# A change to a kernel

A Trainium2 kernel in raw Bass. Each change is traced through the code before it is run; then its result is given, and at the end why.

## The inputs

From the reference program:

~~~python
kernel_name = 'mk_decoder_postln_d1_seqx_r4_3c1b0a'
~~~

The reference program's inputs, by name, type and shape:

~~~text
x: float32 [16, 256, 256]
ctx_1024: float32 [16, 256, 256]
L0_attn_Wq: float32 [256, 256]
L0_attn_bq: float32 [256]
L0_attn_Wk: float32 [256, 256]
L0_attn_bk: float32 [256]
L0_attn_Wv: float32 [256, 256]
L0_attn_bv: float32 [256]
L0_attn_Wo: float32 [256, 256]
L0_attn_bo: float32 [256]
L0_xattn_in_proj_w: float32 [768, 256]
L0_xattn_in_proj_b: float32 [768]
L0_xattn_out_proj_w: float32 [256, 256]
L0_xattn_out_proj_b: float32 [256]
L0_ffn_router_weight: float32 [32, 256]
L0_ffn_router_bias: float32 [32]
L0_ffn_gate_w: float32 [32, 128, 256]
L0_ffn_up_w: float32 [32, 128, 256]
L0_ffn_down_w: float32 [32, 256, 128]
L0_ffn_shared_gate_w: float32 [256, 256]
L0_ffn_shared_up_w: float32 [256, 256]
L0_ffn_shared_down_w: float32 [256, 256]
~~~

## The kernel

This version passes the check below. Parts that the changes do not touch are left out, as marked.

~~~python
import numpy as np
import concourse.bass as bass
from concourse import mybir
from contextlib import ExitStack
P = 128
D = 256
DK = D // P
S = 256
T = S // P
H, HD = 16, 16
CH = 64
NP = H // 2
E, EI = 32, 128
GRP, GE = 4, E // 4
TOPK, TOPG = 4, 2
SH = 256
ROUTE_SCALE = 2.5
LN_EPS = 1e-5
BIG = 1e30
RW = D + 2
UNROLL = 8
ROWS = 16
YS = 4
FT = 2
STEPS = 12
VW = 2 * 2 * HD
SEMAPHORES = (
    "a_gb", "a_hg", "a_k", "a_norm", "a_num", "a_pTa", "a_pTb", "a_pr", "a_prT", "a_q", "a_sc", "a_sha", "a_shb",
    "a_tanh", "a_v", "a_vo", "a_x1", "a_x1T", "a_x2", "a_x2T", "a_xbT", "a_yb", "a_z", "g_frs", "g_iota", "g_pow1",
    "g_pow2", "g_row", "g_rs1", "g_rs2", "g_xc", "g_xc2", "ld_base", "ld_cT", "ld_const", "ld_qk", "ld_vo", "ld_w",
# ... lines 31 to 39 stand in the diff
    n = nseq * S
    blocks = (n * TOPK + E * (P - 1)) // P
    return n, P + n, blocks
def constants(nseq):
    n, region, blocks = shapes(nseq)
    p = np.arange(P)
    table = -(-blocks // UNROLL) * UNROLL
    parts = [
        np.eye(P),
        (p[:, None] < p[None, :]),
        np.ones((P, P)),
        (p[:, None] // HD % 2 == np.arange(2)[None]),
        np.concatenate([((np.arange(38)[None] - 6) % 8 // 2 == 0) & (p[:, None] // CH == (a + np.arange(38)[None]) % 2)
                        for a in range(2)], axis=1),
        np.concatenate([p[:, None] == 32 * q + np.arange(P)[None] // HD for q in range(4)], axis=1),
        np.tile(np.arange(E) * region + P + 1.0, (P, 1)),
        (p[:, None] <= np.arange(E)[None]),
        np.tile(np.arange(table), (P, 1)),
        p[:, None],
        n * TOPK + np.arange(blocks)[None, :] * P + p[:, None],
    ]
    at, out = 0, {}
    for name, a in zip(("ident", "before", "ones", "headmask", "denmask", "spread", "region", "upto", "blockno", "part", "nowhere"), parts):
        out[name] = (at, a.shape[1])
        at += a.shape[1]
    return out, np.concatenate([a.astype(np.float32) for a in parts], axis=1)
def build(nc, d, out):
    F32, I32 = mybir.dt.float32, mybir.dt.int32
    ALU, ACT, AX = mybir.AluOpType, mybir.ActivationFunctionType, mybir.AxisListType
    nseq = d["x"].shape[0]
    N, REGION, BLOCKS = shapes(nseq)
    CC, _ = constants(nseq)
    TABLE = CC["blockno"][1]
    TILES = N // P
    routed = nc.dram_tensor("routed", (E * REGION, RW), F32).ap()
    y = nc.dram_tensor("y", (TOPK * N + BLOCKS * P, D), F32).ap()
    base = nc.dram_tensor("base", (N, D), F32).ap()
    ctx = ExitStack()
    with ctx:
        def sb(name, shape, dt=F32):
            return ctx.enter_context(nc.sbuf_tensor(f"{name}_tile", shape, dt))
        def sem(name):
            return ctx.enter_context(nc.semaphore(name))
        banks = ctx.enter_context(nc.psum_tensor("banks", [P, 8, 512], F32))
        bank = [banks[:, b, :] for b in range(8)]
# ... lines 85 to 97 left out
        w_flat = w_expert[:, :, :].rearrange("p e n -> p (e n)")
        w_attn = w_flat[:, E * 3 * D - DK * 4 * D:].rearrange("p (k j n) -> p k j n", k=DK, j=4)
        bo_rows = w_flat[0:1, DK * 3 * P:DK * 3 * P + 2 * D].rearrange("p (j n) -> p j n", j=2)
        rep = w_flat[:, 0:DK * 3 * P].rearrange("p (k j n) -> p k j n", k=DK, j=3)
# ... lines 102 to 157 left out
        ve2 = [sa(f"ve2{u}", [P, T]) for u in range(2)]
        rs2 = sa("rs2", [P, T])
        x2 = [sa(f"x2{u}", [P, T, D]) for u in range(2)]
        x2T = sa("x2T", [P, DK, S])
        hs = sa("hs", [P, DK, S])
        acc_sb = sa("acc_sb", [P, T, D])
        row = sa("row", [P, TOPK, T, RW])
        sc = sa("sc", [P, T, E])
        sfc = sa("sfc", [P, T, E])
        g8 = sa("g8", [P, T, GRP, 8])
        gs = sa("gs", [P, T, GRP + 6])
        gm = sa("gm", [P, T, 8])
        gv = sa("gv", [P, T, 8])
        gr = sa("gr", [P, T, GRP + 6])
        gsel = sa("gsel", [P, T, GRP])
        tmp = sa("tmp", [P, T, E + 4])
        em = sa("em", [P, T, 8])
        ev = sa("ev", [P, T, 8])
        er = sa("er", [P, T, E + 4])
        msel = sa("msel", [P, T, E])
        wsum = sa("wsum", [P, T])
        wraw = sa("wraw", [P, T, E])
        mine = sa("mine", [P, T, TOPK, E])
        key = sa("key", [P, T, E])
        slot = sa("slot", [P, T, 8])
        idx = sa("idx", [P, T, TOPK], I32)
        ctx_a.close()
        past = sb("past", [E, TABLE])
        tab = sb("tab", [1, 4, TABLE])
        tab_i = sb("tab_i", [1, 2, TABLE], I32)
        onehot = sb("onehot", [E, TABLE])
        away = sb("away", [P, BLOCKS], I32)
# ... lines 190 to 198 stand in the diff
        base_sb = sb("base_sb", [P, TILES, D])
        f4 = [w_flat[:, u * TOPK * FT * D:(u + 1) * TOPK * FT * D].rearrange("p (k t d) -> p k t d", k=TOPK, t=FT)
              for u in range(STEPS)]
        fst = [sb(f"fst{u}", [P, FT, 6]) for u in range(STEPS)]
        fag = [sb(f"fag{u}", [P, FT, 2]) for u in range(STEPS)]
        fve = [sb(f"fve{u}", [P, FT]) for u in range(STEPS)]
        frs = [sb(f"frs{u}", [P, FT]) for u in range(STEPS)]
        fnmr = [sb(f"fnmr{u}", [P, FT]) for u in range(STEPS)]
        SEM = {name: sem(name) for name in SEMAPHORES}
        def after(e, semaphore, value):
            if value > 0:
                e.wait_ge(semaphore, value)
        class Own:
            def __init__(self, e, name):
                self.e, self.name, self.n = e, name, 0
            def __call__(self, ins):
                self.n += 1
                ins.then_inc(SEM[self.name], 1)
                self.e.wait_ge(SEM[self.name], self.n)
        def number(turn, u):
            return turn * UNROLL + u
        def values(engine, row, n):
            _, v = nc.values_load_multi_w_load_instructions(
                tab_i[0:1, row, n:n + UNROLL], engines=[engine], min_val=0, max_val=(E * REGION - P, (E - 1) * 3 * D)[row],
                skip_runtime_bounds_check_because="the table is clamped to the experts and their regions for any counts")
            return {n + u: v[u] for u in range(UNROLL)}
        blk = ctx.enter_context(nc.Block())
        def live(i):
            return 0 <= i < nseq
        def transpose(e, o, i):
            return e.transpose(o, i, ident)
        def pe_setup(e):
# ... lines 231 to 241 left out
            e.wait_ge(SEM["v_rep"], 1)
# ... lines 243 to 258 left out
        def pe_z(e, i):
            e.wait_ge(SEM["ld_xT"], 16 * (i + 1))
            after(e, SEM["a_pTb"], i - 1)
            after(e, SEM["v_key"], i - 3)
            after(e, SEM["v_mx"], i)
# ... lines 264 to 268 left out
        def pe_vo(e, i):
# ... lines 270 to 273 left out
            after(e, SEM["v_o"], i - 1)
# ... lines 275 to 295 left out
        def pe_av1(e, i):
            e.wait_ge(SEM["a_prT"], i + 1)
            e.wait_ge(SEM["a_vo"], i + 1)
            after(e, SEM["v_shb"], i)
# ... lines 300 to 304 left out
        def pe_x1T(e, i):
            e.wait_ge(SEM["a_x1"], i + 1)
            after(e, SEM["v_ve1"], min(i + 1, nseq))
# ... lines 308 to 311 left out
        def pe_k(e, i):
            e.wait_ge(SEM["ld_cT"], 16 * (i + 1))
            after(e, SEM["v_shb"], i)
# ... lines 315 to 339 left out
        def pe_scores2(e, i):
# ... lines 341 to 345 left out
            after(e, SEM["v_hs"], i - 2)
# ... lines 347 to 356 left out
        def pe_pTa(e, i):
            e.wait_ge(SEM["a_sha"], i + 1)
            after(e, SEM["v_shb"], min(i + 1, nseq))
# ... lines 360 to 364 left out
        def pe_pTb(e, i):
# ... lines 366 to 368 left out
            after(e, SEM["v_key"], i - 2)
            after(e, SEM["v_mx"], min(i + 2, nseq))
# ... lines 371 to 403 left out
        def pe_spread(e, i):
            e.wait_ge(SEM["v_rden"], i + 1)
            after(e, SEM["v_rden"], min(i + 1, nseq))
# ... lines 407 to 414 left out
        def pe_out2(e, i):
            e.wait_ge(SEM["v_o"], i + 1)
            after(e, SEM["v_h1"], i - 1)
            after(e, SEM["v_ve2"], i)
# ... lines 419 to 423 left out
        def pe_x2T(e, i):
            e.wait_ge(SEM["a_x2"], i + 1)
            after(e, SEM["a_sc"], i)
            after(e, SEM["v_o"], min(i + 2, nseq))
# ... lines 428 to 441 left out
        def pe_gate(e, i):
            e.wait_ge(SEM["a_x2T"], i + 1)
            e.wait_ge(SEM["ld_w"], 16 * 3)
            after(e, SEM["v_h1"], i)
            after(e, SEM["v_ve2"], min(i + 2, nseq))
# ... lines 447 to 451 left out
        def pe_up(e, i):
# ... lines 453 to 455 left out
            after(e, SEM["v_hs"], i)
# ... lines 457 to 461 left out
        def pe_shared_out(e, i):
            e.wait_ge(SEM["v_hs"], i + 1)
            after(e, SEM["a_num"], min(i + 3, nseq))
            after(e, SEM["a_q"], min(i + 4, nseq))
            after(e, SEM["a_vo"], min(i + 5, nseq))
            after(e, SEM["v_acc"], i)
            for t in range(T):
                for k in range(DK):
                    m = e.matmul(bank[0][:, t * D:(t + 1) * D], hs[:, k, t * P:(t + 1) * P], w_shared_out[:, k, :],
                                 start=k == 0, stop=k == DK - 1)
            m.then_inc(SEM["p_shout"], 1)
        def pe_rank(e, i):
            e.wait_ge(SEM["v_msel"], i + 1)
            after(e, SEM["a_pTb"], min(i + 3, nseq))
            after(e, SEM["v_key"], i)
            f = lambda a: a[:, :, :].rearrange("p t x -> p (t x)")
            e.matmul(bank[1][:, 0:T * E], c("before"), f(msel), start=True, stop=False)
            m = e.matmul(bank[1][:, 0:T * E], c("ones"), f(macc), start=False, stop=True)
            m.then_inc(SEM["p_rank"], 1)
        def pe_tables(e):
            e.wait_ge(SEM["v_key"], nseq)
            e.wait_ge(SEM["v_acc"], nseq)
            e.matmul(bank[7][0:E, 0:1], macc[:, 0, :], c("ones")[:, 0:1], start=True, stop=True)\
                .then_inc(SEM["p_tab"], 1)
            e.wait_ge(SEM["v_nblk"], 1)
            e.matmul(bank[7][0:E, 1:2], c("upto", E), nblk[:, :], start=True, stop=True).then_inc(SEM["p_tab"], 1)
            e.wait_ge(SEM["v_onehot"], 1)
            e.matmul(bank[5][0:1, 0:TABLE], counts[:, :], onehot[:, :], start=True, stop=True)
            e.matmul(bank[6][0:1, 0:TABLE], c("ones", E)[:, 0:1], past[:, :], start=True, stop=True)
            e.matmul(bank[6][0:1, TABLE:2 * TABLE], nblk[:, :], past[:, :], start=True, stop=True)\
                .then_inc(SEM["p_tab"], 1)
            e.wait_ge(SEM["v_adr"], 1)
            e.matmul(bank[5][:, 0:BLOCKS], c("ones", 1), tab[:, 3, 0:BLOCKS], start=True, stop=True)\
                .then_inc(SEM["p_tab"], 1)
# ... lines 496 to 510 stand in the diff
                                 xbT[u % 2][:, k * P:(k + 1) * P], start=k == 0, stop=k == DK - 1)
            m.then_inc(SEM["p_gu"], 1)
# ... lines 513 to 520 stand in the diff
            return a.rearrange("p t d -> p (t d)")
        def part(g, k):
            return flat(f4[g % STEPS][:, k, 0:OUTS[g][1], :])
        def base_rows(g):
            j, n = OUTS[g]
            return flat(base_sb[:, j:j + n, :])
        def sum_rows(g):
            return bank[g % 8][:, 0:OUTS[g][1] * D]
        def sync_out(e):
            for a in range(YS):
                e.wait_ge(SEM[f"st_y{a}"], 16 * ((BLOCKS - 1 - a) // YS + 1))
            for g, (j, n) in enumerate(OUTS):
                u = g % STEPS
                after(e, SEM[f"st_out{u}"], 16 * (g // STEPS))
                e.dma_start(f4[u][:, :, 0:n, :],
                            y[0:TOPK * N, :].rearrange("(k p j) d -> p k j d", k=TOPK, p=P)[:, :, j:j + n, :])\
                    .then_inc(SEM[f"ld_f{u}"], 16)
        def pe_out(e):
            def bases(g):
                e.matmul(sum_rows(g), ident, base_rows(g), start=True, stop=False)
            e.wait_ge(SEM["ld_base"], 16)
            e.wait_ge(SEM["a_xbT"], BLOCKS)
            bases(0)
            bases(1)
            e.wait_ge(SEM["v_hb"], BLOCKS)
            bases(2)
            bases(3)
            bases(4)
            bases(5)
            e.wait_ge(SEM["a_yb"], BLOCKS)
            bases(6)
            bases(7)
            for g in range(len(OUTS)):
                e.wait_ge(SEM[f"ld_f{g % STEPS}"], 16 * (g // STEPS + 1))
                after(e, SEM["v_sum"], g - 7)
# ... lines 556 to 558 left out
        def vec_out(e, ch):
            def sums(g):
# ... lines 561 to 565 left out
                e.tensor_tensor(part(g, 3), sum_rows(g), part(g, 3), ALU.add).then_inc(SEM["v_sum"], 1)
                e.wait_ge(SEM["v_sum"], g + 1)
# ... lines 568 to 573 left out
                e.tensor_scalar(fve[u][:, 0:n], fag[u][:, 0:n, 1], LN_EPS, None, ALU.add).then_inc(SEM["v_fve"], 1)
            def means(g):
                u, n = g % STEPS, OUTS[g][1]
                e.wait_ge(SEM["g_frs"], g + 1)
                e.scalar_tensor_tensor(fnmr[u][:, 0:n], fag[u][:, 0:n, 0], -1.0, frs[u][:, 0:n], ALU.mult, ALU.mult)\
                    .then_inc(SEM["v_nmr"], 1)
# ... lines 580 to 584 left out
        def pool_out(e):
            for g, (j, n) in enumerate(OUTS):
                u = g % STEPS
                e.wait_ge(SEM["v_fve"], g + 1)
                e.tensor_tensor(frs[u][:, 0:n], fve[u][:, 0:n], fhalf[:, 0:n], ALU.pow).then_inc(SEM["g_frs"], 1)
        def act_out(e):
            for g, (j, n) in enumerate(OUTS):
                u = g % STEPS
                e.wait_ge(SEM["v_nmr"], g + 1)
                for t in range(n):
                    m = e.activation(f4[u][:, 0, t, :], f4[u][:, 3, t, :], ACT.Identity, scale=frs[u][:, t:t + 1],
# ... lines 596 to 603 left out
        def _(e):
            pe_setup(e)
            e.wait_ge(SEM["v_setup"], 1)
            for t in range(nseq + 5):
# ... lines 608 to 613 left out
                if live(t):
                    if t == 0:
                        e.wait_ge(SEM["v_setup"], 2)
# ... lines 617 to 635 left out
                if live(t):
                    if t == 0:
                        e.wait_ge(SEM["v_setup"], 3)
# ... lines 639 to 659 left out
            e.wait_ge(SEM["v_tab"], 1)
# ... lines 661 to 666 left out
            for n in range(BLOCKS):
                b, u = n // UNROLL, n % UNROLL
                left = BLOCKS - n
                if n % UNROLL == UNROLL // 2 and left > UNROLL // 2:
                    w.update(values(mybir.EngineType.PE, 1, n + UNROLL // 2))
                if left > 3:
                    pe_xbT(e, b, u + 3)
                if left > 2:
                    pe_gu(e, b, u + 2)
                pe_down(e, b, u, w.pop(n))
# ... lines 677 to 685 left out
        def act_k(e, i):
            e.wait_ge(SEM["p_k"], i + 1)
            e.wait_ge(SEM["v_bk"], 1)
            after(e, SEM["p_s2"], i)
            for k in range(DK):
                for hh in range(2):
                    places = slice(0, 4, 3) if hh == 0 else slice(1, 3)
                    m = e.activation(
                        kM[:, k, :, :, :].rearrange("p (t a) h c -> p t (a h) c", a=2)[:, :, places, :],
                        bank[2][:, k * S:(k + 1) * S].rearrange("p (t a c) -> p t a c", a=2, c=CH),
                        ACT.Identity, scale=c("headmask")[:, hh:hh + 1], bias=bk_masked[:, k, hh:hh + 1])
# ... lines 697 to 709 left out
        def act_vo(e, i):
            e.wait_ge(SEM["p_vo"], i + 1)
            e.wait_ge(SEM["v_r"], i + 1)
# ... lines 713 to 716 left out
        def act_tanh(e, i):
            e.wait_ge(SEM["p_s1"], i + 1)
            e.wait_ge(SEM["v_r"], i + 1)
            after(e, SEM["a_pr"], i)
            after(e, SEM["v_mx"], i)
            for t in range(T):
                e.activation(t12[:, 0, t, :], bank[1][:, t * S:(t + 1) * S], ACT.Tanh, scale=0.5, bias=r_half[:, t:t + 1])
                m = e.activation(t12[:, 1, t, :], bank[1][:, t * S:(t + 1) * S], ACT.Tanh, bias=r_sb[:, t:t + 1])
            m.then_inc(SEM["a_tanh"], 1)
        def act_pr(e, i):
            e.wait_ge(SEM["v_mx"], i + 1)
            after(e, SEM["p_prT"], i)
            after(e, SEM["v_ve1"], i)
            for t in range(T):
                m = e.activation(pr[:, t, :], t12[:, 0, t, :], ACT.Exp, scale=0.1, bias=nmx[:, t:t + 1],
# ... lines 732 to 753 left out
        def act_sha(e, i):
            e.wait_ge(SEM["v_sha"], i + 1)
            f = sha[:, :, :].rearrange("p j x -> p (j x)")
            e.activation(f, f, ACT.Exp, scale=HD ** -0.5).then_inc(SEM["a_sha"], 1)
        def act_shb(e, i):
            e.wait_ge(SEM["v_shb"], i + 1)
            f = shb[:, :, :].rearrange("p j x -> p (j x)")
            e.activation(f, f, ACT.Exp, scale=HD ** -0.5).then_inc(SEM["a_shb"], 1)
# ... lines 762 to 769 left out
        def act_num(e, i):
            e.wait_ge(SEM["p_av2"], i + 1)
            after(e, SEM["p_out2"], i)
            after(e, SEM["v_o"], i)
            copy(e, num[:, :, :].rearrange("p a b -> p (a b)"), bank[0][:, :], "a_num")
        def act_norm1(e, i):
            e.wait_ge(SEM["g_rs1"], i + 1)
            after(e, SEM["g_xc2"], i)
            after(e, SEM["p_x1T"], i)
            for t in range(T):
                m = e.activation(x1[:, t, :], xc[:, t, :], ACT.Identity, scale=rs1[:, t:t + 1],
                                 bias=nmr1[:, t:t + 1])
            m.then_inc(SEM["a_x1"], 1)
        def act_norm2(e, i):
            e.wait_ge(SEM["g_rs2"], i + 1)
            after(e, SEM["g_row"], i - 1)
            after(e, SEM["p_x2T"], i - 1)
            after(e, SEM["v_acc"], i - 1)
            for t in range(T):
                m = e.activation(x2[i % 2][:, t, :], xc2[i % 2][:, t, :], ACT.Identity, scale=rs2[:, t:t + 1],
                                 bias=nmr2[:, t:t + 1])
            m.then_inc(SEM["a_x2"], 1)
        def act_sc(e, i):
            e.wait_ge(SEM["p_router"], i + 1)
            after(e, SEM["v_msel"], i)
            after(e, SEM["v_route"], i)
            e.activation(sc[:, :, :].rearrange("p a b -> p (a b)"), bank[7][:, 0:T * E], ACT.Tanh, scale=0.5)\
                .then_inc(SEM["a_sc"], 1)
        def act_gates(e, i):
            e.wait_ge(SEM["p_sg"], i + 1)
            after(e, SEM["p_shout"], i)
            after(e, SEM["v_h1"], i)
            after(e, SEM["v_hs"], i)
            e.activation(hs[:, :, :].rearrange("p a b -> p (a b)"), bank[6][:, :], ACT.Tanh, scale=0.5)\
                .then_inc(SEM["a_hg"], 1)
# ... lines 805 to 817 stand in the diff
            after(e, SEM[f"st_y{n % YS}"], 16 * (n // YS))
            e.activation(yb[n % YS][:, :], bank[6 + u % 2][:, 0:D], ACT.Copy, scale=rowsb[n % ROWS][:, D:D + 1])\
                .then_inc(SEM["a_yb"], 1)
        @blk.scalar
        def _(e):
            e.wait_ge(SEM["v_setup"], 1)
            for t in range(nseq + 5):
                if live(t - 3):
                    act_x2T(e, t - 3)
                if live(t):
                    act_z(e, t)
                if live(t):
                    act_vo(e, t)
                if live(t):
                    act_tanh(e, t)
                if live(t - 1):
                    act_sha(e, t - 1)
                if live(t - 3):
                    act_sc(e, t - 3)
                if live(t - 1):
                    act_shb(e, t - 1)
                if live(t):
                    act_pr(e, t)
                if live(t - 3):
                    act_gates(e, t - 3)
                if live(t):
                    act_prT(e, t)
                if live(t - 1):
                    act_pTa(e, t - 1)
                if live(t - 1):
                    act_pTb(e, t - 1)
                if live(t):
                    act_k(e, t)
# ... lines 851 to 862 left out
            e.wait_ge(SEM["v_tab"], 1)
# ... lines 864 to 868 left out
            for n in range(BLOCKS):
                b, u = n // UNROLL, n % UNROLL
                left = BLOCKS - n
                if left > 3:
                    act_xbT(e, b, u + 3)
                if left > 2:
# ... lines 875 to 877 left out
        def vec_r(e, i, ch):
# ... lines 879 to 881 left out
            after(e, SEM["v_mx"], i)
# ... lines 883 to 886 left out
            e.tensor_scalar(r_half[:, :], r_sb[:, :], 0.5, None, ALU.mult)
            e.tensor_scalar(r_neg[:, :], r_sb[:, :], -1.0, None, ALU.mult).then_inc(SEM["v_r"], 1)
        def vec_th(e, i, ch):
# ... lines 890 to 896 left out
            ch(e.scalar_tensor_tensor(f(t1), f(t2), 1.5, f(t1), ALU.mult, ALU.add))
            ch(e.tensor_reduce(mx[:, :], t1, AX.X, ALU.max))
            e.tensor_scalar(nmx[:, :], mx[:, :], -0.1, None, ALU.mult).then_inc(SEM["v_mx"], 1)
        def stats(e, ch, stats, aggr, neg, ve, told, src):
# ... lines 901 to 906 left out
            e.tensor_scalar(neg[:, :], aggr[:, :, 0], -1.0, None, ALU.mult)
            e.tensor_scalar(ve[:, :], aggr[:, :, 1], LN_EPS, None, ALU.add).then_inc(SEM[told], 1)
        def vec_x1(e, i, ch):
# ... lines 910 to 915 left out
            for t in range(T):
                m = e.scalar_tensor_tensor(xc[:, t, :], bank[5][:, t * D:(t + 1) * D], den[:, t:t + 1],
                                           xc[:, t, :], ALU.mult, ALU.add)
            ch(m)
            stats(e, ch, st1, ag1, neg1, ve1, "v_ve1", xc)
        def vec_mxa(e, i, ch):
            e.wait_ge(SEM["p_s2"], i + 1)
            m = e.tensor_reduce(mxa[:, :, :], banks[:, 2:6, 0:4 * CH].rearrange("p j (a b) -> p j a b", b=CH), AX.X, ALU.max)
            m.then_inc(SEM["v_mxa"], 1)
        def vec_sha(e, i, ch):
            e.wait_ge(SEM["v_mxa"], i + 1)
# ... lines 927 to 933 left out
            m.then_inc(SEM["v_sha"], 1)
        def vec_mxb(e, i, ch):
            e.wait_ge(SEM["p_s2"], i + 1)
            m = e.tensor_reduce(mxb[i % 2][:, :, :], banks[:, 2:6, 4 * CH:8 * CH].rearrange("p j (a b) -> p j a b", b=CH), AX.X, ALU.max)
            m.then_inc(SEM["v_mxb"], 1)
        def vec_shb(e, i, ch):
            e.wait_ge(SEM["v_mxb"], i + 1)
# ... lines 941 to 947 left out
            m.then_inc(SEM["v_shb"], 1)
        def vec_rden(e, i, ch):
            e.wait_ge(SEM["p_den"], i + 1)
            after(e, SEM["p_spread"], i - 1)
            e.reciprocal(rden[i % 2][:, :], bank[7][:, 0:P]).then_inc(SEM["v_rden"], 1)
        def vec_o(e, i, ch):
# ... lines 954 to 956 left out
            e.tensor_tensor(f, bank[7][:, :], f, ALU.mult).then_inc(SEM["v_o"], 1)
        def vec_x2(e, i, ch):
# ... lines 959 to 964 left out
            stats(e, ch, st2, ag2, neg2[i % 2], ve2[i % 2], "v_ve2", xc2[i % 2])
        def vec_route(e, i, ch):
            e.wait_ge(SEM["a_sc"], i + 1)
            after(e, SEM["v_msel"], i)
            ch(e.tensor_scalar(sc[:, :, :], sc[:, :, :], 0.5, 0.5, ALU.mult, ALU.add))
# ... lines 970 to 984 left out
            for t in range(T):
                m = e.tensor_tensor(tmp[:, t, 0:E].rearrange("p (a b) -> p a b", a=GRP),
                                    sfc[:, t, :].rearrange("p (a b) -> p a b", a=GRP),
                                    gsel[:, t, :].rearrange("p (a b) -> p a b", b=1).to_broadcast([P, GRP, GE]),
                                    ALU.mult)
# ... lines 990 to 997 left out
            m.then_inc(SEM["v_route"], 1)
        def vec_choice(e, i, ch):
            e.wait_ge(SEM["v_route"], i + 1)
            after(e, SEM["p_rank"], i)
            after(e, SEM["v_key"], i)
# ... lines 1003 to 1005 left out
            ch(e.tensor_tensor(wraw[:, :, :], sc[:, :, :], msel[:, :, :], ALU.mult))
# ... lines 1007 to 1009 left out
            for t in range(T):
                m = e.tensor_scalar(wraw[:, t, :], wraw[:, t, :], wsum[:, t:t + 1], 0.5 * ROUTE_SCALE,
                                    ALU.mult, ALU.mult)
            m.then_inc(SEM["v_msel"], 1)
        def vec_hs1(e, i, ch):
            e.wait_ge(SEM["a_hg"], i + 1)
            f = hs[:, :, :].rearrange("p a b -> p (a b)")
            e.scalar_tensor_tensor(f, f, 1.0, bank[6][:, :], ALU.add, ALU.mult).then_inc(SEM["v_h1"], 1)
        def vec_hs2(e, i, ch):
            e.wait_ge(SEM["p_su"], i + 1)
            e.wait_ge(SEM["v_h1"], i + 1)
            f = hs[:, :, :].rearrange("p a b -> p (a b)")
            e.tensor_tensor(f, f, bank[3][:, :], ALU.mult).then_inc(SEM["v_hs"], 1)
        def vec_key(e, i, ch):
# ... lines 1024 to 1028 left out
            ch(e.tensor_tensor(key[:, :, :], key[:, :, :], msel[:, :, :], ALU.mult))
# ... lines 1030 to 1036 left out
            ch(e.tensor_tensor(mine[:, :, :, :], mine[:, :, :, :],
                               wraw[:, :, :].rearrange("p t (k x) -> p t k x", k=1).to_broadcast([P, T, TOPK, E]),
                               ALU.mult))
# ... lines 1040 to 1042 left out
            e.tensor_scalar(idx[:, :, :], slot[:, :, 0:TOPK], -1.0, None, ALU.add).then_inc(SEM["v_idx1"], 1)
            e.tensor_scalar(row[:, :, :, D + 1].bitcast(I32), row[:, :, :, D + 1].bitcast(I32), float(T), None, ALU.add)
            e.tensor_reduce(row[:, :, :, D].rearrange("p k t -> p t k"), mine[:, :, :, :], AX.X, ALU.add)\
                .then_inc(SEM["v_key"], 1)
        def vec_acc(e, i, ch):
            e.wait_ge(SEM["p_shout"], i + 1)
            e.wait_ge(SEM["a_x2"], i + 1)
            after(e, SEM["st_base"], 16 * i)
            for t in range(T):
                m = e.scalar_tensor_tensor(acc_sb[:, t, :], bank[0][:, t * D:(t + 1) * D], 0.5, x2[i % 2][:, t, :],
                                           ALU.mult, ALU.add)
            m.then_inc(SEM["v_acc"], 1)
        def vec_tables(e, ch):
            e.wait_ge(SEM["p_tab"], 1)
            ch(e.tensor_copy(counts[:, :], bank[7][0:E, 0:1]))
            ch(e.tensor_scalar(cnt_i[:, :], counts[:, :], float(P - 1), None, ALU.add))
            ch(e.tensor_scalar(cnt_i[:, :], cnt_i[:, :], 7, None, ALU.logical_shift_right))
            e.tensor_copy(nblk[:, :], cnt_i[:, :]).then_inc(SEM["v_nblk"], 1)
            e.wait_ge(SEM["p_tab"], 2)
            ch(e.tensor_copy(upto[:, :], bank[7][0:E, 1:2]))
            e.tensor_tensor(start[:, :], upto[:, :], nblk[:, :], ALU.subtract)
            ch(e.tensor_scalar(past[:, :], c("blockno", E), upto[:, 0:1], None, ALU.is_ge))
            e.scalar_tensor_tensor(onehot[:, :], c("blockno", E), start[:, 0:1], past[:, :], ALU.is_ge, ALU.subtract)\
                .then_inc(SEM["v_onehot"], 1)
            e.wait_ge(SEM["p_tab"], 3)
            ch(e.tensor_tensor(tab[:, 0, :], c("blockno", 1), bank[6][0:1, TABLE:2 * TABLE], ALU.subtract))
            e.tensor_scalar(tab[:, 1, :], bank[6][0:1, 0:TABLE], float(E - 1), None, ALU.min)
            ch(e.tensor_scalar(tab[:, 2, :], bank[5][0:1, 0:TABLE], float(-P), None, ALU.add))
            e.scalar_tensor_tensor(tab[:, 3, :], tab[:, 0, :], float(P), tab[:, 2, :], ALU.mult, ALU.subtract)
            ch(e.scalar_tensor_tensor(tab[:, 0, :], tab[:, 0, :], float(P), tab[:, 2, :], ALU.mult, ALU.min))
            ch(e.scalar_tensor_tensor(tab[:, 0, :], tab[:, 1, :], float(REGION), tab[:, 0, :], ALU.mult, ALU.add))
            e.tensor_scalar(tab_i[:, 0, :], tab[:, 0, :], float(P), None, ALU.add).then_inc(SEM["v_adr"], 1)
            e.tensor_scalar(tab_i[:, 1, :], tab[:, 1, :], float(3 * D), None, ALU.mult).then_inc(SEM["v_tab"], 1)
            e.wait_ge(SEM["p_tab"], 4)
            ch(e.scalar_tensor_tensor(away[:, :], bank[5][:, 0:BLOCKS], c("part")[:, 0:1], c("nowhere"),
                                      ALU.is_gt, ALU.mult))
# ... lines 1079 to 1099 stand in the diff
            e.memset(half_neg[:, :], -0.5).then_inc(SEM["v_const"], 1)
            e.memset(zrow[:, :], 0.0).then_inc(SEM["v_zrow"], 1)
            e.wait_ge(SEM["v_zrow"], 1)
            e.wait_ge(SEM["ld_qk"], 16 * 2)
            for k in range(DK):
                for j, b in enumerate((b_attn[:, k, 0:1], b_attn[:, k, 2:3], b_attn[:, k, 3:4])):
                    m = e.tensor_scalar(rep[:, k, j, :], zrow[:, 0:P], b, None, ALU.add)
            m.then_inc(SEM["v_rep"], 1)
            e.wait_ge(SEM["p_setup"], 1)
            e.tensor_copy(g_qk[:, :, :].rearrange("p a b -> p (a b)"), bank[3][:, :])
            e.tensor_copy(g_vo[:, :, D], bank[4][:, DK:2 * DK])
            e.tensor_copy(g_bias[:, :, :], bank[4][:, 0:4].rearrange("p (j k) -> p k j", j=2)).then_inc(SEM["v_setup"], 1)
            e.wait_ge(SEM["p_setup"], 2)
            e.tensor_copy(g_vo[:, :, 0:D], bank[5][:, :].rearrange("p (a b) -> p a b", a=DK))
            e.tensor_copy(c_bqbk[:, :], bank[6][:, 0:1]).then_inc(SEM["v_setup"], 1)
            e.memset(fhalf[:, :], -0.5)
            e.memset(gs[:, :, :], -BIG)
            e.memset(gv[:, :, :], -BIG)
            e.memset(tmp[:, :, :], -BIG)
            e.memset(ev[:, :, :], -BIG)
            e.memset(vM[:, :, :, :], 0.0)
            ch(e.memset(macc[:, :, :], 0.0))
            e.wait_ge(SEM["g_iota"], 1)
            ch(e.tensor_copy(row[:, :, :, D + 1].bitcast(I32), dest_id[:, :, :]))
            e.wait_ge(SEM["ld_const"], 16 * 5)
            for k in range(DK):
                for hh in range(2):
                    m = e.tensor_scalar(bk_masked[:, k, hh:hh + 1], c("headmask")[:, hh:hh + 1], b_cross[:, k, 1:2], None,
                                        ALU.mult)
            m.then_inc(SEM["v_bk"], 1)
            for t in range(nseq + 5):
                if live(t - 1):
# ... lines 1132 to 1140 left out
                if live(t):
                    vec_th(e, t, ch)
                    if t == 0:
                        e.wait_ge(SEM["p_setup"], 3)
                        e.tensor_copy(c_out[:, :, :].rearrange("p a b -> p (a b)"), bank[6][:, :])\
                            .then_inc(SEM["v_setup"], 1)
                if live(t - 4):
                    vec_acc(e, t - 4, ch)
                if live(t - 3):
                    vec_route(e, t - 3, ch)
                if live(t):
                    vec_x1(e, t, ch)
                if live(t - 3):
                    vec_choice(e, t - 3, ch)
                if live(t - 1):
                    vec_rden(e, t - 1, ch)
                if live(t - 3):
                    vec_hs1(e, t - 3, ch)
                if live(t - 3):
                    vec_hs2(e, t - 3, ch)
                if live(t - 1):
                    vec_o(e, t - 1, ch)
                if live(t - 3):
                    vec_key(e, t - 3, ch)
                if live(t - 1):
                    vec_x2(e, t - 1, ch)
            vec_tables(e, ch)
            e.wait_ge(SEM["v_tab"], 1)
            e.wait_ge(SEM["ld_we"], 16 * nseq)
            w = values(mybir.EngineType.DVE, 1, 0)
            for n in range(WG):
                vec_wgu(e, 0, n, w.pop(n))
            for n in range(2):
                vec_idx(e, n)
            vec_hb(e, 0, 0)
            for n in range(BLOCKS):
                b, u = n // UNROLL, n % UNROLL
# ... lines 1178 to 1187 stand in the diff
        def pool_xc(e, i):
            e.wait_ge(SEM["ld_x"], 16 * (i + 1))
            after(e, SEM["a_x1"], i)
            after(e, SEM["g_rs1"], i)
            after(e, SEM["v_ve1"], i)
            for t in range(T):
                m = e.tensor_tensor(xc[:, t, :], x_sb[:, t, :], c_out[:, 0, :], ALU.add)
            m.then_inc(SEM["g_xc"], 1)
        def pool_rs1(e, i):
            e.wait_ge(SEM["v_ve1"], i + 1)
            after(e, SEM["a_x1"], i)
            e.tensor_tensor(rs1[:, :], ve1[:, :], half_neg[:, :], ALU.pow).then_inc(SEM["g_pow1"], 1)
            e.wait_ge(SEM["g_pow1"], i + 1)
            e.tensor_tensor(nmr1[:, :], neg1[:, :], rs1[:, :], ALU.mult).then_inc(SEM["g_rs1"], 1)
        def pool_rs2(e, i):
            e.wait_ge(SEM["v_ve2"], i + 1)
            after(e, SEM["a_x2"], i)
            e.tensor_tensor(rs2[:, :], ve2[i % 2][:, :], half_neg[:, :], ALU.pow).then_inc(SEM["g_pow2"], 1)
            e.wait_ge(SEM["g_pow2"], i + 1)
            e.tensor_tensor(nmr2[:, :], neg2[i % 2][:, :], rs2[:, :], ALU.mult).then_inc(SEM["g_rs2"], 1)
        def pool_row(e, i):
            e.wait_ge(SEM["a_x2"], i + 1)
            after(e, SEM["st_rowa"], 16 * TOPK * i)
            after(e, SEM["st_rowb"], 16 * TOPK * i)
            for k in range(TOPK):
                m = e.tensor_copy(row[:, k, :, 0:D], x2[i % 2][:, :, :])
            m.then_inc(SEM["g_row"], 1)
        def pool_xc2(e, i):
            e.wait_ge(SEM["a_x1"], i + 1)
            after(e, SEM["a_x2"], i - 1)
            after(e, SEM["g_rs2"], i - 1)
            after(e, SEM["v_ve2"], i - 1)
            for t in range(T):
                m = e.tensor_tensor(xc2[i % 2][:, t, :], x1[:, t, :], c_out[:, 1, :], ALU.add)
            m.then_inc(SEM["g_xc2"], 1)
        def pool_scattera(e, i):
            e.wait_ge(SEM["v_key"], i + 1)
            after(e, SEM["p_s2"], min(i + 4, nseq))
            for k in range(TOPK):
                e.indirect_dma_start(routed, bass.IndirectOffsetOnAxis(ap=idx[:, 0, k:k + 1], axis=0),
                                     row[:, k, 0, :], None).then_inc(SEM["st_rowa"], 16)
        def pool_scatterb(e, i):
            e.wait_ge(SEM["v_key"], i + 1)
            after(e, SEM["p_s2"], min(i + 4, nseq))
            for k in range(TOPK):
                e.indirect_dma_start(routed, bass.IndirectOffsetOnAxis(ap=idx[:, 1, k:k + 1], axis=0),
                                     row[:, k, 1, :], None).then_inc(SEM["st_rowb"], 16)
        @blk.gpsimd
        def _(e):
            e.iota(dest_id[:, :, :], [[N, TOPK], [1, T]], base=-T, channel_multiplier=TILES).then_inc(SEM["g_iota"], 1)
            e.wait_ge(SEM["v_setup"], 3)
            e.wait_ge(SEM["v_const"], 1)
            for t in range(nseq + 5):
                if live(t):
                    pool_xc(e, t)
                if live(t - 3):
                    pool_rs2(e, t - 3)
                if live(t - 4):
                    pool_scattera(e, t - 4)
                if live(t - 1):
                    pool_xc2(e, t - 1)
                if live(t - 4):
                    pool_scatterb(e, t - 4)
                if live(t):
                    pool_rs1(e, t)
                if live(t - 3):
# ... lines 1254 to 1260 stand in the diff
        @blk.sync
        def _(e):
            def load_xT(e, i):
                after(e, SEM["p_s1"], i)
                after(e, SEM["p_vo"], i)
                after(e, SEM["p_z"], i)
                e.dma_start(xT[:, :, :], d["xT"][bass.ds(i, 1), :, :].rearrange("a p (k s) -> p (a k) s", k=DK))\
                    .then_inc(SEM["ld_xT"], 16)
            def load_x(e, i):
                after(e, SEM["g_xc"], i)
                e.dma_start(x_sb[:, :, :], d["x"][bass.ds(i, 1), :, :].rearrange("a (t p) d -> p (a t) d", p=P))\
                    .then_inc(SEM["ld_x"], 16)
            def load_c(e, i):
                after(e, SEM["p_k"], i)
                after(e, SEM["p_v"], i)
                e.dma_start(cT[:, :, :, :, :].rearrange("p k t a s -> p (k t a s)"),
                            d["ctxT"][bass.ds(i, 1), :, :].rearrange("a p s -> p (a s)"))\
                    .then_inc(SEM["ld_cT"], 16)
            def store_acc(e, i):
                e.wait_ge(SEM["v_acc"], i + 1)
                e.dma_start(base.rearrange("(p j) d -> p j d", p=P)[:, i * T:(i + 1) * T, :], acc_sb[:, :, :])\
                    .then_inc(SEM["st_base"], 16)
            def load_rest(e, i):
                if i == 0:
                    e.wait_ge(SEM["v_setup"], 3)
                    e.wait_ge(SEM["v_zrow"], 1)
                    e.dma_start(routed.rearrange("(e r) w -> r e w", e=E)[0:P, :, :],
                                zrow[:, :].rearrange("p (e w) -> p e w", e=1).to_broadcast([P, E, RW]))\
                        .then_inc(SEM["st_zrow"], 16)
                share = E // nseq * 3 * D
                e.dma_start(w_flat[:, bass.ds(i * share, share)],
                            d["w_expert"].rearrange("p e n -> p (e n)")[:, bass.ds(i * share, share)])\
                    .then_inc(SEM["ld_we"], 16)
            e.dma_start(w_attn[:, :, 0:2, :], d["w_attn"][:, :, 0:2, :]).then_inc(SEM["ld_qk"], 16)
            e.dma_start(b_attn[:, :, :], d["b_attn"]).then_inc(SEM["ld_qk"], 16)
            load_xT(e, 0)
            e.dma_start(w_attn[:, :, 2:4, :], d["w_attn"][:, :, 2:4, :]).then_inc(SEM["ld_vo"], 16)
            e.dma_start(const[:, :], d["const"]).then_inc(SEM["ld_const"], 16)
            e.dma_start(b_cross[:, :, :], d["b_cross"]).then_inc(SEM["ld_const"], 16)
            e.dma_start(bo_rows[:, :, :], d["bo_rows"]).then_inc(SEM["ld_const"], 16)
            e.dma_start(w_cross[:, :, :, :], d["w_cross"]).then_inc(SEM["ld_const"], 16)
            e.dma_start(bias_router[:, :], d["bias_router"]).then_inc(SEM["ld_const"], 16)
            load_c(e, 0)
            load_x(e, 0)
            e.dma_start(w_router[:, :, :], d["w_router"]).then_inc(SEM["ld_w"], 16)
            e.dma_start(w_shared_in[:, :, :], d["w_shared_in"]).then_inc(SEM["ld_w"], 16)
            e.dma_start(w_shared_out[:, :, :], d["w_shared_out"]).then_inc(SEM["ld_w"], 16)
            for t in range(nseq + 5):
                if live(t) and t > 0:
                    load_xT(e, t)
                if live(t) and t > 0:
                    load_x(e, t)
                if live(t) and t > 0:
                    load_c(e, t)
                if live(t - 5):
                    store_acc(e, t - 5)
                if live(t - 1):
                    load_rest(e, t - 1)
            e.wait_ge(SEM["v_adr"], 1)
            e.wait_ge(SEM["st_zrow"], 16)
            e.wait_ge(SEM["st_rowa"], 16 * TOPK * nseq)
            e.wait_ge(SEM["st_rowb"], 16 * TOPK * nseq)
            for n in range(BLOCKS):
# ... lines 1324 to 1330 stand in the diff
                    e.wait_ge(SEM["st_base"], 16 * nseq)
                    e.dma_start(base_sb[:, :, :], base.rearrange("(p j) d -> p j d", p=P)).then_inc(SEM["ld_base"], 16)
            sync_out(e)
_SHARED = ("w_attn", "b_attn", "b_cross", "bo_rows", "w_cross", "bias_router", "w_router", "w_shared_in",
           "w_shared_out", "w_expert")
def layouts(i):
    f = lambda n: np.asarray(i[n])
    rows = lambda w: w.reshape(DK, P, *w.shape[1:]).swapaxes(0, 1)
    x, ctx = f("x"), f("ctx_1024")
    cols = lambda a: a.transpose(0, 2, 1).reshape(-1, DK, P, S).transpose(0, 2, 1, 3).reshape(-1, P, DK * S)
    ip, ib = f("L0_xattn_in_proj_w"), f("L0_xattn_in_proj_b")
    gu = np.concatenate([f("L0_ffn_gate_w"), f("L0_ffn_up_w")], axis=1)
    gu = gu.transpose(2, 0, 1).reshape(DK, P, E, 2 * EI).transpose(1, 2, 0, 3).reshape(P, E, 2 * D)
    return {
        "x": x,
        "xT": cols(x),
        "ctxT": cols(ctx).reshape(-1, P, DK * T, 2, CH)[:, :, :, [0, 1, 0], :].reshape(-1, P, 3 * DK * T * CH),
        "w_attn": np.stack([rows(f("L0_attn_Wq")), rows(f("L0_attn_Wk")), rows(f("L0_attn_Wv")),
                            rows(f("L0_attn_Wo").T)], axis=2),
        "b_attn": np.stack([rows(f("L0_attn_bq")), rows(f("L0_attn_bk")), rows(f("L0_attn_bv")),
                            rows(ib[2 * D:])], axis=2),
        "b_cross": np.stack([rows(ib[:D]), rows(ib[D:2 * D])], axis=2),
        "bo_rows": np.stack([f("L0_attn_bo"), f("L0_xattn_out_proj_b")])[None],
        "w_cross": np.stack([rows(ip[:D].T), rows(ip[D:2 * D].T), rows(ip[2 * D:].T),
                             rows(f("L0_xattn_out_proj_w").T)], axis=2),
        "bias_router": np.tile(f("L0_ffn_router_bias"), (P, 1)),
        "w_router": rows(f("L0_ffn_router_weight").T),
        "w_shared_in": rows(np.concatenate([f("L0_ffn_shared_gate_w"), f("L0_ffn_shared_up_w")], axis=0).T),
        "w_shared_out": rows(f("L0_ffn_shared_down_w").T),
        "w_expert": np.concatenate([gu, f("L0_ffn_down_w").transpose(2, 0, 1)], axis=2),
        "const": constants(x.shape[0])[1],
    }
# ... lines 1363 to 1374 left out
~~~

## The check

Each version is built for the chip and then run in the instruction-level simulator with its race detector on. The run must end, and the outputs must be finite and agree with the reference within bounds. A version can fail by a data race, a semaphore race, a deadlock, NaN or inf, wrong values, a read of memory that it has not written, or a refusal by the build. The simulator fills memory that was never written with NaN and refuses most reads of bytes that still belong to an earlier tile. The race detector takes semaphore waits and drains, with what follows from them, as order. Queue order serves between TensorE's matmuls and transposes, except in the row-tile case below; on another engine it does not order a compute instruction's write after an earlier compute instruction's read, whatever the distance. It also counts as data races, when nothing orders them, two engines on one PSUM bank and 32-partition quadrant, reads included; two matmuls from different row tiles of one tiling mode into one bank and quadrant; and two Pool instructions in which different Q7 cores both read or both write the same 16 partitions, the cores being counted from each operand's start partition. A wait on an engine's compute instruction covers its earlier compute instructions. Most reads of SBUF or PSUM bytes last written under another tensor's name are refused, padding included.

## Change 1, to the kernel above

~~~diff
--- before.py
+++ after.py
@@ -31,9 +31,9 @@
     "ld_we", "ld_x", "ld_xT", "p_av1", "p_av2", "p_den", "p_down", "p_gu", "p_k", "p_out2", "p_pTa", "p_pTb",
     "p_prT", "p_q", "p_rank", "p_router", "p_s1", "p_s2", "p_setup", "p_sg", "p_shout", "p_spread", "p_su", "p_sum",
     "p_tab", "p_v", "p_vo", "p_x1T", "p_x2T", "p_xbT", "p_z", "st_base", "st_rowa", "st_rowb", "st_zrow", "v_acc",
-    "v_adr", "v_bk", "v_const", "v_fve", "v_h1", "v_hb", "v_hb1", "v_hs", "v_idx", "v_idx1", "v_key", "v_msel",
-    "v_mx", "v_mxa", "v_mxb", "v_nblk", "v_nmr", "v_o", "v_onehot", "v_own", "v_r", "v_rden", "v_rep", "v_route",
-    "v_setup", "v_sha", "v_shb", "v_sum", "v_tab", "v_ve1", "v_ve2", "v_wgu", "v_zrow",
+    "v_adr", "v_bk", "v_const", "v_fve", "v_h1", "v_hb", "v_hb1", "v_hs", "v_idx1", "v_key", "v_msel", "v_mx",
+    "v_mxa", "v_mxb", "v_nblk", "v_nmr", "v_o", "v_onehot", "v_own", "v_r", "v_rden", "v_rep", "v_route", "v_setup",
+    "v_sha", "v_shb", "v_sum", "v_tab", "v_ve1", "v_ve2", "v_wgu", "v_zrow",
     *(f"{n}{u}" for n in ("ld_f", "st_out") for u in range(STEPS)),
     *(f"ld_row{u}" for u in range(ROWS)), *(f"st_y{u}" for u in range(YS)))
 def shapes(nseq):
@@ -190,9 +190,9 @@
         rowsb = [sb(f"rowsb{u}", [P, RW]) for u in range(ROWS)]
         idcol = [sb(f"idcol{u}", [P, 1], I32) for u in range(ROWS)]
         xbT = [sb(f"xbT{u}", [P, D]) for u in range(2)]
-        gb = [sb(f"gb{u}", [P, EI]) for u in range(2)]
+        gb = [sb(f"gb{u}", [P, EI]) for u in range(4)]
         hb1 = [sb(f"hb1_{u}", [P, EI]) for u in range(2)]
-        hb = [sb(f"hb{u}", [P, EI]) for u in range(2)]
+        hb = [sb(f"hb{u}", [P, EI]) for u in range(4)]
         WG = 4
         wgu = [sb(f"wgu{u}", [P, DK * D]) for u in range(WG)]
         yb = [sb(f"yb{u}", [P, D]) for u in range(YS)]
@@ -496,15 +496,14 @@
         def pe_xbT(e, b, u):
             n = number(b, u)
             e.wait_ge(SEM[f"ld_row{n % ROWS}"], 16 * (n // ROWS + 1))
-            after(e, SEM["a_xbT"], n - 1)
             for k in range(DK):
                 m = transpose(e, bank[u % 2][:, k * P:(k + 1) * P], rowsb[n % ROWS][:, k * P:(k + 1) * P])
             m.then_inc(SEM["p_xbT"], 1)
         def pe_gu(e, b, u):
             n = number(b, u)
             e.wait_ge(SEM["a_xbT"], n + 1)
-            e.wait_ge(SEM["v_wgu"], n + 1)
-            after(e, SEM["v_hb"], n - 3)
+            if n < WG - 1:
+                e.wait_ge(SEM["v_wgu"], n + 1)
             for h in range(2):
                 for k in range(DK):
                     m = e.matmul(bank[2 + u % 4][:, h * P:(h + 1) * P], wgu[u % WG][:, k * D + h * EI:k * D + (h + 1) * EI],
@@ -513,8 +512,7 @@
         def pe_down(e, b, u, w):
             n = number(b, u)
             e.wait_ge(SEM["v_hb"], n + 1)
-            after(e, SEM["a_yb"], n - 1)
-            e.matmul(bank[6 + u % 2][:, 0:D], hb[u % 2][:, :], w_flat[:, bass.ds(w + 2 * D, D)],
+            e.matmul(bank[6 + u % 2][:, 0:D], hb[u % 4][:, :], w_flat[:, bass.ds(w + 2 * D, D)],
                      start=True, stop=True).then_inc(SEM["p_down"], 1)
         OUTS = [(j, min(FT, TILES - 1 - j)) for j in range(0, TILES - 1, FT)] + [(TILES - 1, 1)]
         def flat(a):
@@ -805,13 +803,11 @@
         def act_xbT(e, b, u):
             n = number(b, u)
             e.wait_ge(SEM["p_xbT"], n + 1)
-            after(e, SEM["p_gu"], n - 1)
             copy(e, xbT[u % 2][:, :], bank[u % 2][:, 0:D], "a_xbT")
         def act_gb(e, b, u):
             n = number(b, u)
             e.wait_ge(SEM["p_gu"], n + 1)
-            after(e, SEM["v_hb"], n - 1)
-            e.activation(gb[u % 2][:, :], bank[2 + u % 4][:, 0:EI], ACT.Tanh, scale=0.5).then_inc(SEM["a_gb"], 1)
+            e.activation(gb[u % 4][:, :], bank[2 + u % 4][:, 0:EI], ACT.Tanh, scale=0.5).then_inc(SEM["a_gb"], 1)
         def act_yb(e, b, u):
             n = number(b, u)
             e.wait_ge(SEM["p_down"], n + 1)
@@ -1079,21 +1075,20 @@
         def vec_hb(e, b, u):
             n = number(b, u)
             e.wait_ge(SEM["a_gb"], n + 1)
-            e.scalar_tensor_tensor(hb1[u % 2][:, :], gb[u % 2][:, :], 1.0, bank[2 + u % 4][:, 0:EI],
+            e.scalar_tensor_tensor(hb1[u % 2][:, :], gb[u % 4][:, :], 1.0, bank[2 + u % 4][:, 0:EI],
                                    ALU.add, ALU.mult).then_inc(SEM["v_hb1"], 1)
             e.wait_ge(SEM["v_hb1"], n + 1)
-            after(e, SEM["p_down"], n - 1)
-            e.tensor_tensor(hb[u % 2][:, :], hb1[u % 2][:, :], bank[2 + u % 4][:, EI:2 * EI], ALU.mult)\
+            e.tensor_tensor(hb[u % 4][:, :], hb1[u % 2][:, :], bank[2 + u % 4][:, EI:2 * EI], ALU.mult)\
                 .then_inc(SEM["v_hb"], 1)
         def vec_idx(e, n):
             e.wait_ge(SEM[f"ld_row{n % ROWS}"], 16 * (n // ROWS + 1))
-            after(e, SEM[f"st_y{n % YS}"], 16 * ((n - ROWS) // YS + 1))
             e.tensor_tensor(idcol[n % ROWS][:, :], rowsb[n % ROWS][:, D + 1:RW].bitcast(I32), away[:, n:n + 1],
-                            ALU.max).then_inc(SEM["v_idx"], 1)
+                            ALU.max)
         def vec_wgu(e, b, u, w):
             n = number(b, u)
-            after(e, SEM["p_gu"], n - WG + 1)
-            e.tensor_copy(wgu[u % WG][:, :], w_flat[:, bass.ds(w, DK * D)]).then_inc(SEM["v_wgu"], 1)
+            m = e.tensor_copy(wgu[u % WG][:, :], w_flat[:, bass.ds(w, DK * D)])
+            if n < WG:
+                m.then_inc(SEM["v_wgu"], 1)
         @blk.vector
         def _(e):
             ch = Own(e, "v_own")
@@ -1178,10 +1173,10 @@
                 left = BLOCKS - n
                 if n % UNROLL == 2 and left > 6:
                     w.update(values(mybir.EngineType.DVE, 1, n + 6))
+                if left > WG:
+                    vec_wgu(e, b, u + WG, w.pop(n + WG))
                 if left > 1:
                     vec_hb(e, b, u + 1)
-                if left > WG:
-                    vec_wgu(e, b, u + WG, w.pop(n + WG))
                 if left > 2:
                     vec_idx(e, n + 2)
             vec_out(e, ch)
@@ -1254,7 +1249,6 @@
                     pool_row(e, t - 3)
             for n in range(BLOCKS):
                 e.wait_ge(SEM["a_yb"], n + 1)
-                e.wait_ge(SEM["v_idx"], n + 1)
                 e.indirect_dma_start(y, bass.IndirectOffsetOnAxis(ap=idcol[n % ROWS][:, :], axis=0), yb[n % YS][:, :],
                                      None).then_inc(SEM[f"st_y{n % YS}"], 16)
             pool_out(e)
@@ -1324,7 +1318,6 @@
                 if n % UNROLL == 0:
                     at = values(mybir.EngineType.SP, 0, n)
                 if n >= ROWS:
-                    e.wait_ge(SEM["p_xbT"], n - ROWS + 1)
                     e.wait_ge(SEM[f"st_y{n % YS}"], 16 * ((n - ROWS) // YS + 1))
                 e.dma_start(rowsb[n % ROWS][:, :], routed[bass.ds(at[n], P), :]).then_inc(SEM[f"ld_row{n % ROWS}"], 16)
                 if n == ROWS:
~~~

### Trace

1. Diff in order.
- `SEMAPHORES`: `v_idx` goes.
- `gb` and `hb` go from 2 to 4 slots, indexed `u % 4`.
- `pe_xbT`: loses `a_xbT >= n-1` (banks 0-1).
- `pe_gu`: waits on `v_wgu` only for n < 3; loses `v_hb >= n-3` (banks 2-5).
- `pe_down`: loses `a_yb >= n-1` (banks 6-7); reads `hb[u % 4]`.
- `act_xbT`: loses `p_gu >= n-1`. `act_gb`: loses `v_hb >= n-1`.
- `vec_hb`: loses `p_down >= n-1`. `vec_idx`: loses its `st_y` wait and its increment.
- `vec_wgu`: loses `p_gu`; increments only for n < 4.
- Vector loop: `vec_wgu(n+4)` moves ahead of `vec_hb(n+1)`.
- Pool loses the `v_idx` wait. Sync loses the `p_xbT` wait for n >= 16.

2. Names and space. The printed `v_idx` uses all go (`v_idx1` is another name). Growth is four tiles of 128 fp32, 2048 bytes per partition; the total cannot be formed from the printed lines. `UNROLL` = 8 is a multiple of 4 and 2, so `u % 4` equals n % 4 and `u % 2` equals n % 2 in `pe_xbT(b, u + 3)` and the like.

3. Is `wgu` read before it is written? `pe_gu(0..2)` wait for `v_wgu` 1..3. `pe_gu(3)` runs in PE trip 1, after `pe_down(0)` waited `v_hb >= 1`; `vec_hb(0)` follows all four prologue `vec_wgu`. `pe_gu(4)`, trip 2, follows `pe_down(1)` with `v_hb >= 2`; `vec_hb(1)` is in Vector trip 0, now after `vec_wgu(4)`. For m = 20, `pe_down(17)` waits `v_hb >= 18`; `vec_hb(17)` sits in Vector trip 16 behind `vec_wgu(20)`. The swapped order supplies this edge.

4. Is `wgu` overwritten under a matmul? `vec_wgu(n+4)` needs `pe_gu(n)` finished. The preceding `vec_hb(n)` waited `a_gb >= n+1`, and `act_gb(n)` waited `p_gu >= n+1`. With n = 0 this is the prologue's `vec_hb(e, 0, 0)`. Covered.

5. Banks 2-5. `pe_gu(m)` overwrites what `vec_hb(m-4)` and `act_gb(m-4)` read. `pe_down(m-3)` in the trip before waited `v_hb >= m-2`, above the removed m-3. Bank 5 at m = 3 was read by the `away` instruction; that precedes `vec_hb(0)` on Vector. No hole.

6. Rings `gb` and `hb`. `act_gb(m)` needs `vec_hb(m-4)`: `p_gu >= m+1` follows `pe_down(m-3)`, which waited `v_hb >= m-2`. `vec_hb(m)` needs `pe_down(m-4)`: `a_gb >= m+1`, then `p_gu >= m+1`, and `pe_gu(m)` follows `pe_down(m-3)`. Matmuls start and complete in program order by the Trainium skill's TensorE page. For `hb1[m % 2]`, the wait `v_hb1 >= m` of block m-1 lies on an instruction after the `tensor_tensor` of m-2, so that read is covered.

7. Banks 0-1 and `xbT`. `pe_xbT(m)`, trip m-3, follows `pe_gu(m-1)` of trip m-4, which waited `a_xbT >= m`, more than the needed m-1. `act_xbT(m)` needs `pe_gu(m-2)`: it waits `p_xbT >= m+1`, and `pe_xbT(m)` follows `pe_gu(m-1)` itself, since that lies in trip m-3-0 only if m-1 = (m-3)+2.
Correction: `pe_gu(m-1)` is in trip m-3, after `pe_xbT(m)`; the earlier one is `pe_gu(m-2)` in trip m-4, with `a_xbT >= m-1`. That equals the removed count exactly, and `pe_gu(m-2)` precedes `pe_xbT(m)` as `act_xbT` requires. The prologue order for `pe_xbT(2)` against `pe_gu(0)` is in left-out lines 661-666 and is not judged.

8. `idcol` and `rowsb`. Pool's `a_yb >= n+1` leads to `p_down >= n+1`, to `v_hb >= n+1`; `vec_hb(n)` in Vector trip n-1 follows `vec_idx(n)` of trip n-2, or of the prologue for n = 0, 1. For n >= 16, the load waits for `st_y` of n-16, whose scatter waited `a_yb`, behind which lie `pe_xbT(n-16)` and `vec_idx(n-16)`. `vec_idx(n)` waits for that load, so the scatter's read of `idcol` has ended. Sound.

9. Banks 6-7, steady state. `pe_down(m)` writes `bank[6 + u % 2]`, read by `act_yb(m-2)`. What replaces `a_yb >= m-1`? In PE trip m, `pe_gu(m+2)` runs first and waits `a_xbT >= m+3`. `act_xbT(m+2)` is in ACT trip m-1, after everything of trip m-2, `act_yb(m-2)` included. For m = 10: `a_xbT >= 13`, `act_xbT(12)` in ACT trip 9, `act_yb(8)` in trip 8. Ordered, but only while `if left > 2` holds.

10. Last trips, B = `BLOCKS`. At m = B-3, `left` is 3, `pe_gu(B-1)` waits `a_xbT >= B`; `act_xbT(B-1)` is in ACT trip B-4, after `act_yb(B-5)`. Enough.
At m = B-2, `left` is 2: neither `pe_xbT` nor `pe_gu` runs. `pe_down(B-2)` waits only `v_hb >= B-1`. It must follow `act_yb(B-4)`. `vec_hb(B-2)` waits `a_gb >= B-1`; `act_gb(B-2)` belongs to ACT trip B-4. Is `act_yb(B-4)` before or after it there? The call lines are among left-out 875-877, but the printed `if left > 2:` directly precedes them, and its body must hold the gb call, while `act_yb` must run for every block (`pe_out` waits `a_yb >= BLOCKS`), so it falls after the conditional. Hence `act_gb(B-2)` precedes `act_yb(B-4)`, and the a_gb count says nothing of that read.

11. Any other path from `act_yb(B-4)` to `pe_down(B-2)`? Vector waits in the loop are `a_gb`, `v_hb1` and `ld_row`. The latest `ld_row` wait before `vec_hb(B-2)` is in `vec_idx(B-2)`, and its load waited for stores of block B-18 on that slot. PE's last `ld_row` wait is for B-1, reaching store B-17. PE's greatest `a_xbT` wait reaches act trip B-4's first call, after `act_yb(B-5)`. None includes `act_yb(B-4)`.

12. m = B-1 likewise: `v_hb >= B` leads to `act_gb(B-1)` in ACT trip B-3, ahead of `act_yb(B-3)`, whose bank `pe_down(B-1)` overwrites. Before, `a_yb >= n-1` closed both. The PSUM page warns that a TensorE write against a ScalarE read of one bank and quadrant is a collision and is not arbitrated.

13. Weighing. The wait chains run forward, so no deadlock appears, and the orders still needed from the remaining removed waits printed here, with `gb` and `hb` at four slots, are implied. The drain of the pipeline leaves two matmuls into banks 6 and 7 with no order after ACT's reads of blocks B-4 and B-3. A detector that goes by semaphore order should report that whatever the timing. Forecast: a data race on PSUM.

Verdict before the run: it fails with a data race (chance of passing: 10 in 100).

### Result

The version failed with a data race.

~~~text
PsumBankConflict: PSUM bank conflict (core 0): PE WRITE(banks) and the earlier Activation READ(banks) both use PSUM bank 7, partitions 0-31, and nothing orders them: the earlier instruction is Activation instruction #1081 and engine PE is only synchronized with Activation instructions through #1080.
Prior Instruction I-9528 : ACT Activation wait:S[st_y3]>=608 out=[dt.float32@yb3_tile_set:[[256, 128], [1, 256]]] in=[dt.float32@banks_set+3584:[[4096, 128], [1, 256]], 0, dt.float32@rowsb11_tile_set+256:[[258, 128], [1, 1]], 0] func=ActivationFunctionType.Copy  update:S[a_yb]++1
Current Instruction I-6982 :  PE Matmult out=[dt.float32@banks_set+3584:[[4096, 128], [1, 256]]] in=[dt.float32@w_expert_tile_set:R[PE_tmp_6980][[24576, 128], [1, 256]], dt.float32@hb1_tile_set:[[128, 128], [1, 128]]] start_tensor_calc=True stop_tensor_calc=True tile_size=(128, 128) tile_position=(0, 0)  update:S[p_down]++1
~~~

## Trying a fix

Step 10 found this fault. `st_y3` >= 608 with `rowsb11` makes the Activation reader `act_yb(155)`; the PE writer with `hb1` is `pe_down(157)`, both on bank 7. Step 12 gives the sister case, so the repair restores the `a_yb` wait for the last two blocks only.

~~~diff
--- before.py
+++ after.py
@@ -513,4 +513,6 @@
             n = number(b, u)
             e.wait_ge(SEM["v_hb"], n + 1)
+            if n >= BLOCKS - 2:
+                e.wait_ge(SEM["a_yb"], n - 1)
             e.matmul(bank[6 + u % 2][:, 0:D], hb[u % 4][:, :], w_flat[:, bass.ds(w + 2 * D, D)],
                      start=True, stop=True).then_inc(SEM["p_down"], 1)
~~~

A count of n - 1 on `a_yb` covers `act_yb(n - 2)`, the last reader of the bank, and `act_yb(n - 2)` needs only the earlier `pe_down(n - 2)` and older stores, so no cycle arises. Earlier blocks keep the `a_xbT` path of step 9. The tail behind the reported matmul was not yet checked; `pe_out` still waits for `a_xbT`, `v_hb` and `a_yb` at `BLOCKS`, so a second fault looks unlikely. Chance of passing: 92 in 100.

The patched version passed the check.

The run passes with both restored waits; the one before `pe_down(157)` closes the reported pair, while the pair of blocks B-3 and B-1 was not tested alone, and the patched version was not run on a chip. It cures the fault and gives up the removal for two blocks. "needs only the earlier `pe_down(n - 2)` and older stores" is false: `act_yb(n - 2)` also queues behind `act_gb(n)`, whose `pe_gu(n)` precedes the new wait, so no cycle arises. That order on Activation rests on the left-out lines 875 to 877, as step 10 infers them.

## Why change 1 failed

The check counts two engines on one PSUM bank and quadrant as a race unless waits order them, and the Trainium skill's PSUM page agrees. Before the change `after(e, SEM["a_yb"], n - 1)` in `pe_down` gave that order for every block that reuses a bank after an `act_yb`; with the change the last two blocks have none. On a chip nothing holds the matmul back while `act_yb` may still wait for its store. A collision or an overwritten result can follow (not run).

The trace in hindsight. The forecast was right, and for the real cause. Steps 10 and 11 decided it, with step 9 showing where the cover ends.

Step 7 first said "follows `pe_gu(m-1)`" of an earlier trip. `pe_gu(m-1)` is in trip m-3, after `pe_xbT(m)`; the same step corrected this to `pe_gu(m-2)` with `a_xbT >= m-1`.

Step 10 inferred the place of `act_yb` from left-out lines; #1080 and #1081 bear it out. The prologue order left open in step 7 is settled for the checker by the pass of the patched version. Step 12's second pair, blocks B-3 and B-1, was not reported; the repair covers it too.

To carry over. When a wait is dropped because a prefetch call for a later block implies it, check the last trips, where the guard (`left > 2`) removes that call, and see whether the remaining waits reach the same read.
